# A change to a kernel

A Trainium2 kernel in Tile for eight cores. Each change is traced through the code before it is run; then its result is given, and at the end why.

## The inputs

From the reference program:

~~~python
kernel_name = 'mk_adaln_d2_jaxref_r8_9ef1ff'
~~~

The reference program's inputs, by name, type and shape, before any split over the cores:

~~~text
L0_attn_x: bfloat16 [2, 1024, 128]
L0_attn_Wq: bfloat16 [128, 128]
L0_attn_bq: bfloat16 [128]
L0_attn_Wl: bfloat16 [128, 32]
L0_attn_bl: bfloat16 [32]
L0_attn_Wk: bfloat16 [32, 128]
L0_attn_bk: bfloat16 [128]
L0_attn_Wv: bfloat16 [32, 128]
L0_attn_bv: bfloat16 [128]
L0_attn_Wo: bfloat16 [128, 128]
L0_attn_bo: bfloat16 [128]
L0_ffn_router_w: bfloat16 [8, 128]
L0_ffn_w1_w: bfloat16 [8, 512, 128]
L0_ffn_w1_b: bfloat16 [8, 512]
L0_ffn_w2_w: bfloat16 [8, 128, 512]
L0_ffn_w2_b: bfloat16 [8, 128]
L0_ffn_wg_w: bfloat16 [8, 512, 128]
L0_ffn_wg_b: bfloat16 [8, 512]
L0_c: bfloat16 [2, 128]
L0_wmod: bfloat16 [128, 768]
L1_attn_Wq: bfloat16 [128, 128]
L1_attn_bq: bfloat16 [128]
L1_attn_Wk: bfloat16 [128, 128]
L1_attn_bk: bfloat16 [128]
L1_attn_Wv: bfloat16 [128, 128]
L1_attn_bv: bfloat16 [128]
L1_attn_Wo: bfloat16 [128, 128]
L1_attn_bo: bfloat16 [128]
L1_ffn_shared_w1: bfloat16 [512, 128]
L1_ffn_shared_w2: bfloat16 [128, 512]
L1_ffn_experts_w1: bfloat16 [8, 512, 128]
L1_ffn_experts_w2: bfloat16 [8, 128, 512]
L1_ffn_gate_w: bfloat16 [8, 128]
L1_c: bfloat16 [2, 128]
L1_wmod: bfloat16 [128, 768]
~~~

## The kernel

This version passes the check below.

~~~python
import math
from concourse import mybir
import concourse.bass as bass
from concourse.kernels.custom_comms.mesh import tile_mesh_allgather_device
F32 = mybir.dt.float32
BF = mybir.dt.bfloat16
ACT = mybir.ActivationFunctionType
ALU = mybir.AluOpType
AX = mybir.AxisListType
GROUPS = [list(range(8))]
H = 16
SCALE = 8 ** -0.5
LIMIT = 60.0
NA = 4
I32 = mybir.dt.int32
def input_shard_spec():
    return {
        "L0_attn_x": ("core_a", None, None),
        "L0_c": ("core_a", None),
        "L1_c": ("core_a", None),
    }
def kernel(tc, ins, outs):
    nc = tc.nc
    V, S, P, T = nc.vector, nc.scalar, nc.gpsimd, nc.tensor
    out = outs[0]
    with tc.sbuf_pool(name="sb", bufs=1) as sb, \
            tc.sbuf_pool(name="wk", bufs=2) as wk, \
            tc.psum_pool(name="psc", bufs=2) as psc, \
            tc.psum_pool(name="psb", bufs=2) as psb, \
            tc.psum_pool(name="psm", bufs=2) as psm:
        EN = mybir.EngineType
        zz = sb.tile([128, 512], BF, name="zz")
        idb = sb.tile([128, 128], BF, name="idb")
        idf = sb.tile([128, 128], F32, name="idf")
        hm = sb.tile([128, H], F32, name="hm")
        hmb16 = sb.tile([128, H], BF, name="hmb16")
        ones = sb.tile([1, 512], BF, name="ones")
        epst = sb.tile([128, 1], F32, name="epst")
        vx = sb.tile([128, 8, H, 9], BF, name="vx")
        P.memset(epst[:], 1e-5)
        mh = sb.tile([128, 1], F32, name="mh")
        P.memset(mh[:], -0.5)
        tiny = sb.tile([128, 1], F32, name="tiny")
        P.memset(tiny[:], 1e-30)
        ee = sb.tile([128, 1], F32, name="ee")
        P.memset(ee[:], math.e)
        P.memset(idb[:], 0.0)
        P.affine_select(out=idb[:], in_=idb[:], pattern=[[-1, 128]], compare_op=ALU.not_equal,
                        fill=1.0, base=0, channel_multiplier=1)
        P.memset(hm[:], 1.0)
        P.affine_select(out=hm[:], in_=hm[:], pattern=[[-8, H]], compare_op=ALU.is_ge,
                        fill=0.0, base=0, channel_multiplier=1)
        P.affine_select(out=hm[:], in_=hm[:], pattern=[[8, H]], compare_op=ALU.is_ge,
                        fill=0.0, base=7, channel_multiplier=-1)
        hms = sb.tile([128, H], F32, name="hms")
        P.tensor_scalar(hms[:], hm[:], SCALE, None, ALU.mult)
        def load(name, shape, eng, view=None, dst=None):
            t = dst
            if t is None:
                t = sb.tile(shape, BF, name="w_" + name)
                t = t[:]
            src = ins[name]
            if view == "col":
                src = src[:].unsqueeze(1)
            elif view == "cT":
                src = src[0:1, :].rearrange("o d -> d o")
            elif len(src.shape) == 1:
                src = src[:].unsqueeze(0)
            else:
                src = src[:, :]
            eng.dma_start(out=t, in_=src)
            return t
        SQ, AQ, PQ = nc.sync, nc.scalar, nc.gpsimd
        xk = sb.tile([128, 8, 128], BF, name="xk")
        xsrc = ins["L0_attn_x"][0].rearrange("(p t) d -> p t d", p=128)
        SQ.dma_start(out=xk[:], in_=xsrc)
        cT = [load("L0_c", [128, 1], AQ, "cT"), None]
        wmod = [load("L0_wmod", [128, 768], AQ), None]
        tc.keep_in_program_order(S.preload_act_table_set("natural_log_exp_and_others"))
        Wl0 = load("L0_attn_Wl", [128, 32], SQ)
        Wkv0 = sb.tile([32, 2, 128], BF, name="Wkv0")
        load("L0_attn_Wk", None, SQ, dst=Wkv0[:, 0, :])
        load("L0_attn_Wv", None, SQ, dst=Wkv0[:, 1, :])
        Wq0 = load("L0_attn_Wq", [128, 128], SQ)
        bq0 = load("L0_attn_bq", [128, 1], SQ, "col")
        bl0 = load("L0_attn_bl", [32, 1], SQ, "col")
        bv0 = load("L0_attn_bv", [128, 1], SQ, "col")
        Wo0 = load("L0_attn_Wo", [128, 128], SQ)
        bo0 = load("L0_attn_bo", [1, 128], SQ)
        rw0 = load("L0_ffn_router_w", [8, 128], SQ)
        cT[1] = load("L1_c", [128, 1], SQ, "cT")
        wmod[1] = load("L1_wmod", [128, 768], SQ)
        P.memset(vx[:, :, :, 8:9], 1.0)
        P.memset(idf[:], 0.0)
        P.affine_select(out=idf[:], in_=idf[:], pattern=[[-1, 128]], compare_op=ALU.not_equal,
                        fill=1.0, base=0, channel_multiplier=1)
        wgT = sb.tile([128, 1, 4096], BF, name="wgT")
        w1T = sb.tile([128, 1, 4096], BF, name="w1T")
        w2T = sb.tile([128, 4, 1024], BF, name="w2T")
        v1T = sb.tile([128, 1, 4608], BF, name="v1T")
        v2T = sb.tile([128, 4, 1152], BF, name="v2T")
        tr = SQ.dma_start_transpose
        tr(out=wgT[:], in_=ins["L0_ffn_wg_w"][:, :, :].rearrange("e f d -> (e f) d"))
        tr(out=w1T[:], in_=ins["L0_ffn_w1_w"][:, :, :].rearrange("e f d -> (e f) d"))
        tr(out=w2T[:], in_=ins["L0_ffn_w2_w"][:, :, :].rearrange("e d f -> (e d) f"))
        tr(out=v1T[:, :, 0:512], in_=ins["L1_ffn_shared_w1"][:, :])
        tr(out=v1T[:, :, 512:4608], in_=ins["L1_ffn_experts_w1"][:, :, :].rearrange("e f d -> (e f) d"))
        tr(out=v2T[:, :, 0:128], in_=ins["L1_ffn_shared_w2"][:, :])
        tr(out=v2T[:, :, 128:1152], in_=ins["L1_ffn_experts_w2"][:, :, :].rearrange("e d f -> (e d) f"))
        mods = [None, None]
        def modulation(l):
            e = sb.tile([128, 1], F32, name=f"ce{l}")
            S.activation(e[:], cT[l], ACT.Exp, scale=-1.0)
            yield
            V.tensor_scalar(e[:], e[:], 1.0, None, ALU.add)
            yield
            V.reciprocal(e[:], e[:])
            yield
            scf = sb.tile([128, 1], F32, name=f"scf{l}")
            V.tensor_tensor(scf[:], cT[l], e[:], ALU.mult)
            yield
            sc = sb.tile([128, 2], BF, name=f"sc{l}")
            V.tensor_copy(sc[:, 0:1], scf[:])
            yield
            V.tensor_tensor(sc[:, 1:2], scf[:], sc[:, 0:1], ALU.subtract)
            yield
            pm = psm.tile([128, 4, 2], F32, name="pm", tag="m")
            for i, ch in enumerate((0, 1, 3, 4)):
                T.matmul(pm[:, i, :], wmod[l][:, ch * 128:(ch + 1) * 128], sc[:], start=True, stop=True)
            yield
            mcol = sb.tile([128, 4], F32, name=f"mcol{l}")
            V.reduce_sum(mcol[:], pm[:], axis=AX.X)
            yield
            V.tensor_scalar(mcol[:].rearrange("p (a b) -> p a b", b=2)[:, :, 1], mcol[:].rearrange("p (a b) -> p a b", b=2)[:, :, 1],
                            1.0, None, ALU.add)
            mods[l] = (mcol, sc)
            yield
        def gates(l):
            mcol, sc = mods[l]
            scb = sb.tile([128, 2, 128], BF, name=f"scb{l}")
            V.tensor_copy(scb[:], sc[:].unsqueeze(2).to_broadcast([128, 2, 128]))
            yield
            pg = psm.tile([128, 2, 128], F32, name="pg", tag="m")
            for i, ch in enumerate((2, 5)):
                for j in range(2):
                    T.matmul(pg[:, i, :], scb[:, j, :], wmod[l][:, ch * 128:(ch + 1) * 128],
                             start=(j == 0), stop=(j == 1))
            gr = sb.tile([128, 2, 128], F32, name=f"gr{l}")
            V.tensor_copy(gr[:], pg[:])
            sg = sb.tile([128, 2, 128], F32, name=f"sg{l}")
            V.tensor_scalar(sg[:], gr[:], 0.0, 2.0, ALU.is_ge, ALU.mult)
            mg = sb.tile([128, 2, 128], F32, name=f"mg{l}")
            V.scalar_tensor_tensor(mg[:], gr[:], -1.0, gr[:], ALU.mult, ALU.max)
            V.tensor_scalar(mg[:], mg[:], 0.25, None, ALU.max)
            gab = sb.tile([128, 2, 128], F32, name=f"gab{l}")
            V.scalar_tensor_tensor(gab[:], sg[:], -1.0, mg[:], ALU.add, ALU.mult)
            mods[l] = (mcol, gab)
        st = sb.tile([128, 8, 6], F32, name="st0")
        mv = sb.tile([128, 8, 2], F32, name="mv0")
        r0 = sb.tile([128, 8], F32, name="r0")
        xnT = sb.tile([128, 8, 128], BF, name="xnT")
        kts = [sb.tile([128, 512], BF, name=f"kT{i}") for i in range(2)]
        xf = xnT[:].rearrange("p a b -> p (a b)")
        def warm(n):
            for _ in range(n):
                w = psc.tile([128, 512], F32, name="warm", tag="sc")
                T.matmul(w[:], zz[:, 0:128], zz[:], start=True, stop=True)
        nb = sb.tile([128, 8], F32, name="nb0")
        def stats(h):
            for i in range(h * 4, h * 4 + 4):
                V.bn_stats(st[:, i, :], xk[:, i, :])
                yield
            for i in range(h * 4, h * 4 + 4):
                V.bn_aggr(mv[:, i, :], st[:, i, :])
            sl = slice(h * 4, h * 4 + 4)
            S.activation(r0[:, sl], mv[:, sl, 1], ACT.Ln, bias=epst[:])
            S.activation(r0[:, sl], r0[:, sl], ACT.Exp, scale=-0.5)
            yield
        def normed(i, eng):
            xn = wk.tile([128, 128], BF, name="xn", bufs=8)
            if eng is S:
                S.activation(xn[:], xk[:, i, :], ACT.Identity, scale=r0[:, i:i + 1], bias=nb[:, i:i + 1])
            else:
                eng.tensor_scalar(xn[:], xk[:, i, :], mv[:, i, 0:1], r0[:, i:i + 1], ALU.subtract, ALU.mult)
            return xn
        region = tc.manual_schedule(engines={EN.PE, EN.DVE, EN.Activation})
        with region:
            V.memset(zz[:], 0.0)
            warm(6)
            pidp = nc.tensor.partition_id()
            own = nc.tensor.snap((pidp % 4) * 128)
            pidv = nc.vector.partition_id()
            V.memset(ones[:], 1.0)
            V.tensor_copy(hmb16[:], hm[:])
            warm(2)
            m0 = modulation(0)
            s0 = stats(0)
            for _ in range(5):
                next(m0)
                next(s0)
            next(m0)
            next(m0)
            pwl = psm.tile([32, 128], BF, name="pwl", tag="m")
            T.transpose(pwl[:], Wl0, idb[:])
            warm(2)
            wlT = sb.tile([32, 128], BF, name="wlT")
            wkv = sb.tile([128, 2, 128], BF, name="wkv")
            wq = sb.tile([128, 128], BF, name="wq")
            s1 = stats(1)
            next(s1)
            next(s1)
            next(s1)
            V.scalar_tensor_tensor(nb[:, 0:4], mv[:, 0:4, 0], -1.0, r0[:, 0:4], ALU.mult, ALU.mult)
            xns = [normed(0, P), normed(1, V), normed(2, S), normed(3, S)]
            V.tensor_copy(wlT[:], pwl[:])
            next(s1)
            next(s1)
            next(m0)
            next(m0)
            pkv = psm.tile([128, 256], F32, name="pkvw", tag="m")
            T.matmul(pkv[:], wlT[:], Wkv0[:].rearrange("p a b -> p (a b)"), start=True, stop=True)
            px0 = psb.tile([128, 4, 128], BF, name="px", tag="ptx")
            for t in range(4):
                T.transpose(px0[:, t, :], xns[t][:], idb[:])
            mcol0 = mods[0][0]
            V.tensor_scalar(wkv[:].rearrange("p a b -> p (a b)"), pkv[:], mcol0[:, 1:2], None, ALU.mult)
            S.copy(xnT[:, 0:4, :], px0[:])
            V.scalar_tensor_tensor(nb[:, 4:8], mv[:, 4:8, 0], -1.0, r0[:, 4:8], ALU.mult, ALU.mult)
            V.tensor_scalar(wq[:], Wq0, mcol0[:, 1:2], None, ALU.mult)
            sab = sb.tile([128, 1], BF, name="sab")
            V.tensor_copy(sab[:], mcol0[:, 0:1])
            xns = [normed(4, V), normed(5, V), normed(6, V), normed(7, S)]
            pcq = psm.tile([128, 1], F32, name="pcq", tag="m")
            T.matmul(pcq[:], Wq0, sab[:], start=True, stop=True)
            cq = sb.tile([128, 1], F32, name="cq")
            V.tensor_tensor(cq[:], pcq[:], bq0, ALU.add)
            pk0 = psc.tile([128, 512], F32, name="pk", tag="sc")
            T.matmul(pk0[:], wkv[:, 0, :], xf[:, 0:512], start=True, stop=True)
            S.copy(kts[0][:], pk0[:])
            qT = sb.tile([128, 2, 128], BF, name="qT")
            def project_q(s):
                p = psm.tile([128, 128], F32, name="pq", tag="m")
                T.matmul(p[:], wq[:], xf[:, bass.ds(own + s * 512, 128)], start=True, stop=True)
                return p
            pq0 = project_q(0)
            pvs = [psb.tile([128, 4, H, 8], F32, name="pvv", tag="ptx")]
            for i in range(4):
                T.matmul(pvs[0][:, i].rearrange("p h d -> p (h d)"), xnT[:, i, :], wkv[:, 1, :], start=True, stop=True)
            px1 = psb.tile([128, 4, 128], BF, name="px", tag="ptx")
            for t, xn in enumerate(xns):
                T.transpose(px1[:, t, :], xn[:], idb[:])
            S.copy(xnT[:, 4:8, :], px1[:])
            qms = {}
            def mask_q(h, s0=0, s1=2):
                t = sb.tile([128, s1 - s0, 128], BF, name=f"qm{h}_{s0}")
                V.tensor_scalar(t[:], qT[:, s0:s1, :], hm[:, h:h + 1], None, ALU.mult)
                for s in range(s0, s1):
                    qms[s, h] = t[:, s - s0, :]
            def scores(s, h, sc=None, js=range(8)):
                if sc is None:
                    sc = psc.tile([128, 8, 128], F32, name="sc", tag="sc")
                for j in js:
                    T.matmul(sc[:, j, :], kts[j // 4][:, (j % 4) * 128:(j % 4) * 128 + 128], qms[s, h],
                             start=True, stop=True)
                return sc
            for h in range(2):
                t = sb.tile([128, 128], BF, name=f"qa{h}")
                V.tensor_scalar(t[:], pq0[:], cq[:], hms[:, h:h + 1], ALU.add, ALU.mult)
                qms[0, h] = t[:]
            V.tensor_scalar(qT[:, 0, :], pq0[:], cq[:], SCALE, ALU.add, ALU.mult)
            scs = [scores(0, 0, js=range(4))]
            pk1 = psm.tile([128, 512], F32, name="pk", tag="m")
            T.matmul(pk1[:], wkv[:, 0, :], xf[:, 512:1024], start=True, stop=True)
            scs.append(scores(0, 1, js=range(4)))
            V.tensor_copy(kts[1][:], pk1[:])
            pts = [wk.tile([128, 8, 128], BF, name="pt", bufs=3) for _ in range(2)]
            for h in range(2):
                S.activation(pts[h][:, 0:4, :], scs[h][:, 0:4, :], ACT.Exp)
            mask_q(2, 0, 1)
            pq1 = project_q(1)
            pvs.append(psb.tile([128, 4, H, 8], F32, name="pvv", tag="ptx"))
            for i in range(4):
                T.matmul(pvs[1][:, i].rearrange("p h d -> p (h d)"), xnT[:, 4 + i, :], wkv[:, 1, :], start=True, stop=True)
            for h in range(2):
                scores(0, h, scs[h], range(4, 8))
                S.activation(pts[h][:, 4:8, :], scs[h][:, 4:8, :], ACT.Exp)
            scs.append(scores(0, 2, scs[0]))
            V.tensor_copy(vx[:, 0:4, :, 0:8], pvs[0][:])
            V.tensor_copy(vx[:, 4:8, :, 0:8], pvs[1][:])
            V.tensor_scalar(qT[:, 1, :], pq1[:], cq[:], SCALE, ALU.add, ALU.mult)
            for h in range(3, 5):
                mask_q(h)
            def masks():
                for h in range(5, H):
                    mask_q(h)
                    if h > 5 or h % 2:
                        yield
                for h in range(3):
                    mask_q(h, 1)
                yield
            w2b = load("L0_ffn_w2_b", [8, 128], PQ)
            Wq1 = load("L1_attn_Wq", [128, 128], PQ)
            Wk1 = load("L1_attn_Wk", [128, 128], PQ)
            Wv1 = load("L1_attn_Wv", [128, 128], PQ)
            Wo1 = load("L1_attn_Wo", [128, 128], PQ)
            bq1 = load("L1_attn_bq", [1, 128], PQ)
            bk1 = load("L1_attn_bk", [1, 128], PQ)
            bv1 = load("L1_attn_bv", [1, 128], PQ)
            bo1 = load("L1_attn_bo", [1, 128], PQ)
            rw1 = load("L1_ffn_gate_w", [8, 128], PQ)
            bgr = sb.tile([128, 128], BF, name="bgr")
            P.memset(bgr[:], 0.0)
            PQ.dma_start(out=bgr[0:32, :], in_=ins["L0_ffn_wg_b"][:, :].rearrange("e (c f) -> (e c) f", f=128))
            b1r = sb.tile([128, 128], BF, name="b1r")
            P.memset(b1r[:], 0.0)
            PQ.dma_start(out=b1r[0:32, :], in_=ins["L0_ffn_w1_b"][:, :].rearrange("e (c f) -> (e c) f", f=128))
            x1 = [sb.tile([128, 128], F32, name=f"x1{i}") for i in range(2)]
            h2f = [sb.tile([128, 128], F32, name=f"h2f{i}") for i in range(2)]
            h2a = sb.tile([128, 128], BF, name="h2a")
            h2b = sb.tile([128, 2, 128], BF, name="h2b")
            gate0 = [sb.tile([128, 8], F32, name=f"gate0{i}") for i in range(2)]
            oTs = [sb.tile([128, 128], BF, name=f"oT{i}") for i in range(2)]
            on = sb.tile([128, 2, H, 8], BF, name="on")
            flag = sb.tile([1, 1], I32, name="flag")
            late = {}
            def mod_T(x, mcol, ca, hf, s, early=False):
                st = wk.tile([128, 6], F32, name="mst")
                mv = wk.tile([128, 2], F32, name="mmv")
                V.bn_stats(st[:], x)
                V.bn_aggr(mv[:], st[:])
                r = wk.tile([128, 1], F32, name="mr")
                V.tensor_scalar(r[:], mv[:, 1:2], 1e-5, None, ALU.add)
                P.tensor_tensor(r[:], r[:], mh[:], ALU.pow)
                yield
                xn = wk.tile([128, 128], F32, name="mxn")
                V.tensor_scalar(xn[:], x, mv[:, 0:1], r[:], ALU.subtract, ALU.mult)
                yield
                p = psm.tile([128, 128], F32, name="pmt", tag="m")
                T.transpose(p[:], xn[:], idf[:])
                if not early:
                    yield
                    S.activation(h2b[:, s, :], p[:], ACT.Identity, scale=mcol[:, ca + 1:ca + 2], bias=mcol[:, ca:ca + 1])
                V.tensor_scalar(hf, p[:], mcol[:, ca + 1:ca + 2], mcol[:, ca:ca + 1], ALU.mult, ALU.add)
                if early:
                    P.tensor_copy(h2a[:], hf)
                    P.tensor_copy(h2b[:, s, :], hf)
                yield
            def route(hf, rTt, gate, renorm, early=False):
                p = psm.tile([128, 8], F32, name="pr", tag="m")
                T.matmul(p[:], hf, rTt[:], start=True, stop=True)
                lg = wk.tile([128, 8], F32, name="lg")
                V.tensor_copy(lg[:], p[:])
                m8 = wk.tile([128, 8], F32, name="m8")
                V.max(m8[:], lg[:])
                ex = wk.tile([128, 8], F32, name="ex")
                sm = wk.tile([128, 1], F32, name="sm")
                V.tensor_scalar(ex[:], lg[:], m8[:, 0:1], None, ALU.subtract)
                if early:
                    yield
                    S.activation(ex[:], ex[:], ACT.Exp)
                elif renorm:
                    th = wk.tile([128, 8], F32, name="th")
                    S.activation(th[:], ex[:], ACT.Tanh, scale=0.5)
                    V.tensor_scalar(ex[:], th[:], -1.0, 1.0, ALU.mult, ALU.add)
                    V.reciprocal(ex[:], ex[:])
                    V.scalar_tensor_tensor(ex[:], th[:], 1.0, ex[:], ALU.add, ALU.mult)
                else:
                    P.tensor_tensor(ex[:], ee[:].to_broadcast([128, 8]), ex[:], ALU.pow)
                yield
                mk = wk.tile([128, 8], F32, name="mk")
                V.scalar_tensor_tensor(mk[:], lg[:], m8[:, 1:2], ex[:], ALU.is_ge, ALU.mult)
                V.reduce_sum(sm[:], (mk if renorm else ex)[:], axis=AX.X)
                if not early:
                    yield
                V.reciprocal(sm[:], sm[:])
                if not early:
                    yield
                V.tensor_scalar(gate, mk[:], sm[:], None, ALU.mult)
            def normalise(po, s):
                rl = wk.tile([128, H], F32, name="rl")
                V.reciprocal(rl[:], po[:, :, 8])
                V.tensor_tensor(on[:, s], po[:, :, 0:8], rl[:].unsqueeze(2).to_broadcast([128, H, 8]), ALU.mult)
            def attn_out(s, early=False):
                pt2 = psm.tile([128, 128], BF, name="pot", tag="m")
                T.transpose(pt2[:], on[:, s].rearrange("p h d -> p (h d)"), idb[:])
                oT = oTs[s]
                V.tensor_copy(oT[:], pt2[:])
                yield
                pw = psm.tile([128, 128], F32, name="pw", tag="m")
                T.matmul(pw[:], oT[:], late["Wog0"][:], start=True, stop=False)
                T.matmul(pw[:], ones[:, 0:128], late["bog0"][:], start=False, stop=True)
                if not early:
                    yield
                V.tensor_tensor(x1[s][:], pw[:], xk[:, bass.ds((pidv % 4) + 4 * s, 1), :].rearrange("p o d -> p (o d)"), ALU.add)
                yield from mod_T(x1[s][:], mcol0, 2, h2f[s][:], s, early)
                yield from route(h2f[s][:], late["rT0"], gate0[s][:], False, early)
            def rT(rw, nm):
                p = psm.tile([128, 8], BF, name="prt", tag="m")
                T.transpose(p[:], rw, idb[0:8, 0:8])
                t = sb.tile([128, 8], F32, name=nm)
                V.tensor_copy(t[:], p[:])
                return t
            def scale(w2, n, l):
                gb = sb.tile([128, 128], BF, name=f"gb16{l}")
                V.tensor_copy(gb[:], mods[l][1][:, 1, :])
                yield
                for c in range(4):
                    w = w2[:, c, :].rearrange("p (e d) -> p e d", d=128)
                    V.tensor_tensor(w, w, gb[:].unsqueeze(1).to_broadcast([128, n, 128]), ALU.mult)
                    yield
            def scales():
                yield from scale(w2T, 8, 0)
                yield from scale(v2T, 9, 1)
            def side():
                yield
                [*gates(0)]
                gab = mods[0][1]
                late["Wog0"] = wg = sb.tile([128, 128], BF, name="wog0")
                V.tensor_tensor(wg[:], Wo0, gab[:, 0, :], ALU.mult)
                sq = sb.tile([128, 1280], BF, name="sq")
                P.tensor_tensor(sq[:, 0:256], qT[:].rearrange("p a b -> p (a b)"), qT[:].rearrange("p a b -> p (a b)"), ALU.mult)
                for i in range(2):
                    P.tensor_tensor(sq[:, 256 + i * 512:768 + i * 512], kts[i][:], kts[i][:], ALU.mult)
                yield
                p = psm.tile([32, 1], F32, name="plat", tag="m")
                T.matmul(p[:], Wl0, sab[:], start=True, stop=True)
                lat0 = sb.tile([32, 1], BF, name="lat0")
                V.tensor_tensor(lat0[:], p[:], bl0, ALU.add)
                yield
                yield
                p = psm.tile([128, 1], F32, name="pcv", tag="m")
                T.matmul(p[:], Wkv0[:, 1, :], lat0[:], start=True, stop=True)
                cv = sb.tile([128, 1], BF, name="cv")
                V.tensor_tensor(cv[:], p[:], bv0, ALU.add)
                yield
                p = psm.tile([1, 128], F32, name="pcb", tag="m")
                T.matmul(p[:], cv[:], Wo0, start=True, stop=True)
                br = sb.tile([1, 128], F32, name="br")
                V.tensor_tensor(br[:], p[:], bo0, ALU.add)
                late["bog0"] = bg = sb.tile([1, 128], BF, name="bog0")
                V.tensor_tensor(bg[:], br[:], gab[0:1, 0, :], ALU.mult)
                yield
                mx = sb.tile([H, 3], F32, name="mx")
                for i, (a, n) in enumerate(((0, 256), (256, 512), (768, 512))):
                    p = psm.tile([H, n], F32, name="pb", tag="m")
                    T.matmul(p[:], hmb16[:], sq[:, a:a + n], start=True, stop=True)
                    V.reduce_max(mx[:, i:i + 1], p[:], axis=AX.X)
                    yield
                V.tensor_tensor(mx[:, 1:2], mx[:, 1:2], mx[:, 2:3], ALU.max)
                V.tensor_tensor(mx[:, 0:1], mx[:, 0:1], mx[:, 1:2], ALU.mult)
                yield
                p = psm.tile([1, H], F32, name="pbt", tag="m")
                T.transpose(p[:], mx[:, 0:1], idf[0:H, 0:H])
                b1 = sb.tile([1, 1], F32, name="bnd")
                V.reduce_max(b1[:], p[:], axis=AX.X)
                V.tensor_scalar(flag[:], b1[:], LIMIT * LIMIT, None, ALU.is_lt)
                m1 = modulation(1)
                for _ in range(6):
                    next(m1)
                yield
                [*m1]
                yield
                g1 = gates(1)
                next(g1)
                yield
                [*g1]
                gab = mods[1][1]
                late["Wog1"] = wg = sb.tile([128, 128], BF, name="wog1")
                V.tensor_tensor(wg[:], Wo1, gab[:, 0, :], ALU.mult)
                late["bog1"] = bg = sb.tile([1, 128], BF, name="bog1")
                V.tensor_tensor(bg[:], bo1, gab[0:1, 0, :], ALU.mult)
                yield
                late["rT0"] = rT(rw0, "rT0")
                w2bg = sb.tile([8, 128], BF, name="w2bg")
                late["w2bg"] = w2bg
                V.tensor_tensor(w2bg[:], w2b, mods[0][1][0:8, 1, :], ALU.mult)
                yield
                late["rT1"] = rT(rw1, "rT1")
                yield
                late["bcol"] = bcol = sb.tile([128, 2, 32], F32, name="bcol")
                for i, t in enumerate((bgr, b1r)):
                    p = psm.tile([128, 32], BF, name="pbc", tag="m")
                    T.transpose(p[:], t[0:32, :], idb[0:32, 0:32])
                    V.tensor_copy(bcol[:, i, :], p[:])
                    yield
            def chain_a():
                yield
                yield
                for _ in attn_out(0, True):
                    yield
                    yield
            units = [(e, 0, 0) for e in range(NA)] + [(e, 1, 0) for e in range(NA)]
            units += [(e, 2, c) for e in range(NA, 8) for c in (0, 2)]
            gls, pls, hhs = {}, {}, {}
            def gl_bias(i):
                return units[i][1] < 2 or units[i][2] == 0
            def po_(i):
                return 512 if units[i][1] < 2 and i % 2 and i > 1 else 0
            def pl_bias(i):
                return i < NA
            def up(i, alloc=True, gl=True, pl=True):
                e, k, c = units[i]
                n = 256 if k == 2 else 128
                h2 = h2a[:] if k == 0 else h2b[:, 1, :] if k == 1 else h2b[:].rearrange("p a b -> p (a b)")
                m = 512 // n
                def mm(dst, w, b, c, m, bias):
                    if bias:
                        T.matmul(dst, b[:], idb[:, e * 4 + c:e * 4 + c + m].unsqueeze(2).to_broadcast([128, m, n]),
                                 start=True, stop=False)
                    for q in range(m):
                        f0 = e * 512 + (c + q) * 128
                        T.matmul(dst[:, q * n:q * n + n], w[:, 0, f0:f0 + 128], h2, start=not bias,
                                 stop=not bias or q == m - 1)
                if alloc and gl:
                    gls[i] = psb.tile([128, 512], F32, name="pgl", tag="ptx")
                if alloc and pl:
                    share = c or po_(i)
                    pls[i] = pls[i - 1] if share else psc.tile([128, 1024], F32, name="pl", tag="sc")
                if gl:
                    mm(gls[i][:], wgT, bgr, c, m, gl_bias(i))
                if pl and c == 0:
                    mm(pls[i][:, po_(i):po_(i) + 4 * n], w1T, b1r, 0, 4, pl_bias(i))
            groups = [(s, h) for s in range(2) for h in range(H)]
            pos = []
            extra = [masks(), side()]
            for g, (s, h) in enumerate(groups):
                if h == 0:
                    po = psb.tile([128, H, 9], F32, name="po", tag="ptx")
                    pos.append(po)
                if g < 2:
                    pt = pts[g]
                else:
                    pt = wk.tile([128, 8, 128], BF, name="pt", bufs=3)
                    S.activation(pt[:], scs[g][:], ACT.Exp)
                if g == 1:
                    scs.append(scores(*groups[3], scs[1]))
                elif 0 < g < 30:
                    scs.append(scores(*groups[g + 2]))
                elif g == 30:
                    up(0)
                for j in range(8):
                    T.matmul(po[:, h, :], pt[:, j, :], vx[:, j, h, :], start=(j == 0), stop=(j == 7))
                if h == H - 1:
                    normalise(po, s)
                    if s == 0:
                        extra.append(chain_a())
                        extra.append(scales())
                for x in list(extra):
                    next(x, None)
                if g == 22:
                    safe = nc.values_load(flag[0:1, 0:1], min_val=0, max_val=1)
        with tc.If(safe == 0):
            vxf = vx[:].rearrange("p j h d -> p j (h d)")
            onf = on[:].rearrange("p s h d -> p (s h d)")
            sc = pls[0]
            po = psm.tile([128, 9], F32, name="pof", tag="m")
            pp = psm.tile([128, 8, 128], BF, name="ppf", tag="m")
            for s in range(2):
                with tc.For_i(0, H) as h:
                    qh = wk.tile([128, 128], BF, name="qh")
                    V.tensor_scalar(qh[:], qT[:, s, :], hm[:, bass.ds(h, 1)], None, ALU.mult)
                    for j in range(2):
                        T.matmul(sc[:, j * 512:j * 512 + 512], qh[:], kts[j][:], start=True, stop=True)
                    m = wk.tile([128, 1], F32, name="fm_")
                    V.reduce_max(m[:], sc[:], axis=AX.X)
                    V.tensor_scalar(m[:], m[:], -1.0, None, ALU.mult)
                    pe = wk.tile([128, 8, 128], BF, name="pt", bufs=3)
                    S.activation(pe[:].rearrange("p a b -> p (a b)"), sc[:], ACT.Exp, bias=m[:])
                    for j in range(8):
                        T.transpose(pp[:, j, :], pe[:, j, :], idb[:])
                    pt = wk.tile([128, 8, 128], BF, name="pt", bufs=3)
                    V.tensor_copy(pt[:], pp[:])
                    for j in range(8):
                        T.matmul(po[:, 0:9], pt[:, j, :], vxf[:, j, bass.ds(h * 9, 9)], start=(j == 0), stop=(j == 7))
                    rf = wk.tile([128, 1], F32, name="rf")
                    V.reciprocal(rf[:], po[:, 8:9])
                    V.tensor_scalar(onf[:, bass.ds(h * 8 + s * 128, 8)], po[:, 0:8], rf[:], None, ALU.mult)
            for _ in attn_out(0, True):
                pass
            up(0, False)
        Wog1, bog1, rT1, bcol = late["Wog1"], late["bog1"], late["rT1"], late["bcol"]
        gT = [sb.tile([8, 128], BF, name=f"gT{i}") for i in range(2)]
        acc = [sb.tile([128, 128], F32, name=f"acc{i}") for i in range(2)]
        accp = [sb.tile([128, 128], F32, name=f"accp{i}") for i in range(2)]
        def bias2():
            for s in range(2):
                p = psm.tile([8, 128], F32, name="pgt", tag="m")
                T.transpose(p[:], gate0[s][:], idf[:])
                V.tensor_copy(gT[s][:], p[:])
                yield
            for s in range(2):
                p = psm.tile([128, 128], F32, name="pb2", tag="m")
                T.matmul(p[:], gT[s][:], late["w2bg"][:], start=True, stop=True)
                V.tensor_tensor(acc[s][:], p[:], x1[s][:], ALU.add)
                P.tensor_tensor(accp[s][:], accp[s][:], acc[s][:], ALU.add)
                yield
        peo = {}
        x2 = sb.tile([128, 2, 128], F32, name="x2")
        def down(i):
            e, k, c = units[i]
            if k == 2 and c == 0:
                return
            for s in (0, 1) if k == 2 else (k,):
                o = s * 128 if k == 2 else 0
                peo[i, s] = p = psm.tile([128, 128], F32, name="peo", tag="m")
                for q in range(4):
                    T.matmul(p[:], hhs[i][:, q, o:o + 128], w2T[:, q, e * 128:(e + 1) * 128],
                             start=(q == 0), stop=(q == 3))
        def gated(i):
            e = units[i][0]
            for s in range(2):
                if (i, s) not in peo:
                    continue
                p = peo[i, s]
                g = gate0[s][:, e:e + 1]
                if e == 7:
                    V.scalar_tensor_tensor(x2[:, s, :], p[:], g, accp[s][:], ALU.mult, ALU.add)
                elif e == 0:
                    S.activation(accp[s][:], p[:], ACT.Copy, scale=g)
                else:
                    t = wk.tile([128, 128], F32, name="dn", bufs=4)
                    S.activation(t[:], p[:], ACT.Copy, scale=g)
                    P.tensor_tensor(accp[s][:], accp[s][:], t[:], ALU.add)
        mcol1, gab1 = mods[1]
        with tc.manual_schedule(engines={EN.PE, EN.DVE, EN.Activation, EN.Pool}):
            chain_b = attn_out(1)
            bias = bias2()
            up(1, gl=False)
            next(chain_b)
            up(1, pl=False)
            next(chain_b)
            hooks = {(0, 1): [chain_b], (1, 1): [chain_b], (2, 0): [chain_b], (2, 1): [chain_b], (3, 1): [chain_b],
                     (5, 1): [chain_b] * 3, (8, 2): [bias], (9, 2): [bias], (11, 2): [bias], (12, 2): [bias]}
            def hook(i, j):
                for x in hooks.get((i, j), ()):
                    next(x, None)
            ys = {}
            def gelu(i):
                e, k, c = units[i]
                ys[i] = y = wk.tile([128, 512], BF, name="y", bufs=4)
                n = 256 if k == 2 else 128
                if gl_bias(i):
                    S.activation(y[:], gls[i][:], ACT.Gelu)
                else:
                    for q in range(2):
                        b = e * 4 + c + q
                        S.activation(y[:, q * n:q * n + n], gls[i][:, q * n:q * n + n], ACT.Gelu, bias=bcol[:, 0, b:b + 1])
            for i, (e, k, c) in enumerate(units):
                if i not in ys:
                    gelu(i)
                y, n = ys[i], 256 if k == 2 else 128
                hook(i, 0)
                hhs[i] = hhs[i - 1] if c else wk.tile([128, 4, n], BF, name=f"hh{n}", bufs=5 if k < 2 else 4)
                if pl_bias(i):
                    V.tensor_tensor(hhs[i][:].rearrange("p a b -> p (a b)"), pls[i][:, po_(i):po_(i) + 512], y[:], ALU.mult)
                else:
                    for q in range(512 // n):
                        b = e * 4 + c + q
                        V.scalar_tensor_tensor(hhs[i][:, c + q, :], pls[i][:, po_(i) + (c + q) * n:po_(i) + (c + q) * n + n],
                                               bcol[:, 1, b:b + 1], y[:, q * n:q * n + n], ALU.add, ALU.mult)
                        hook(i, 2 + q)
                if i == 2:
                    gelu(3)
                hook(i, 1)
                if i > 2:
                    gated(i - 3)
                if i > 1:
                    down(i - 2)
                if i + 2 < len(units):
                    up(i + 2)
            n = len(units)
            gated(n - 3)
            down(n - 1)
            gated(n - 1)
            hmb = hm[:].unsqueeze(2).to_broadcast([128, H, 8])
            v1 = sb.tile([128, 2, 129], BF, name="v1")
            P.memset(v1[:], 1.0)
            evr = sb.tile([128, 8, 9], F32, name="evr")
            pay = sb.tile([128, 9], F32, name="pay")
            def flat(t):
                return t[:].rearrange("p a b -> p (a b)")
            def rows(p, w, h, bias):
                T.matmul(flat(p), ones[:, 0:128], bias.unsqueeze(1).to_broadcast([1, 2, 128]), start=True, stop=False)
                yield
                for s in range(2):
                    T.matmul(p[:, s, :], h[s][:], w, start=False, stop=(s == 1))
                yield
            tc.keep_in_program_order(S.preload_act_table_set("natural_log_exp_and_others"))
            pk1 = psm.tile([128, 2, 128], F32, name="pk1", tag="m")
            pv1 = psm.tile([128, 2, 128], F32, name="pv1", tag="m")
            warm(8)
            st = sb.tile([128, 2, 6], F32, name="n3st")
            mv = sb.tile([128, 2, 2], F32, name="n3mv")
            r = sb.tile([128, 2], F32, name="n3r")
            for s in range(2):
                V.bn_stats(st[:, s, :], x2[:, s, :])
            for s in range(2):
                V.bn_aggr(mv[:, s, :], st[:, s, :])
            S.activation(r[:], mv[:, :, 1], ACT.Ln, bias=epst[:])
            S.activation(r[:], r[:], ACT.Exp, scale=-0.5)
            kk = None
            h3 = []
            for s in range(2):
                xn = sb.tile([128, 128], F32, name=f"n3xn{s}")
                V.tensor_scalar(xn[:], x2[:, s, :], mv[:, s, 0:1], r[:, s:s + 1], ALU.subtract, ALU.mult)
                p = psb.tile([128, 128], F32, name="pt3", tag="ptx")
                T.transpose(p[:], xn[:], idf[:])
                h = sb.tile([128, 128], BF, name=f"h3{s}")
                if s == 0:
                    S.activation(h[:], p[:], ACT.Identity, scale=mcol1[:, 1:2], bias=mcol1[:, 0:1])
                    kk, vv = rows(pk1, Wk1, h3, bk1), rows(pv1, Wv1, h3, bv1)
                    next(kk)
                    next(vv)
                else:
                    V.tensor_scalar(h[:], p[:], mcol1[:, 1:2], mcol1[:, 0:1], ALU.mult, ALU.add)
                h3.append(h)
            next(kk)
            next(vv)
            pq1 = psc.tile([128, 256], F32, name="pq1", tag="sc")
            T.matmul(pq1[:], bq1, ones[:, 0:256], start=True, stop=False)
            for s in range(2):
                T.matmul(pq1[:, s * 128:s * 128 + 128], Wq1, h3[s][:], start=False, stop=(s == 1))
            w = psc.tile([128, 512], F32, name="warm", tag="sc")
            for _ in range(3):
                T.matmul(w[:], zz[:, 0:128], zz[:], start=True, stop=True)
            def feat(nm, p):
                t = sb.tile([128, 256], F32, name=nm + "e")
                u = sb.tile([128, 256], F32, name=nm + "r")
                f = sb.tile([128, 256], BF, name=nm)
                S.activation(t[:], p, ACT.Exp)
                S.activation(u[:], p, ACT.Relu)
                yield f
                V.scalar_tensor_tensor(f[:], t[:], 1.0, u[:], ALU.min, ALU.add)
                yield
            fk, fq = feat("kf", flat(pk1)), feat("qf", pq1[:])
            kf = next(fk)
            V.tensor_copy(v1[:, :, 0:128], pv1[:])
            qf = next(fq)
            next(fk)
            pkv = psm.tile([128, 129], F32, name="pkv", tag="m")
            for s in range(2):
                T.matmul(pkv[:], kf[:, s * 128:s * 128 + 128], v1[:, s, :], start=(s == 0), stop=(s == 1))
            bd = sb.tile([128, H, 8], F32, name="bd")
            V.tensor_tensor(bd[:], pkv[:, 0:128].rearrange("p (h m) -> p h m", h=H), hmb, ALU.mult)
            V.tensor_copy(pay[:, 8:9], pkv[:, 128:129])
            V.reduce_sum(pay[:, 0:8], bd[:].rearrange("p h m -> p m h"), axis=AX.X)
            next(fq)
            tile_mesh_allgather_device(tc, evr[:], pay[:], "R p f -> S p R f", replica_groups=GROUPS)
            warm(6)
            kvs = sb.tile([128, 9], F32, name="kvs")
            V.reduce_sum(kvs[:], evr[:, bass.ds((pidv // 4) * 4, 4), :].rearrange("p r f -> p f r"), axis=AX.X)
            kvd = sb.tile([128, H, 8], BF, name="kvd")
            kvn = sb.tile([128, H, 8], BF, name="kvn")
            V.tensor_scalar(kvd[:], hmb, kvs[:, 8:9], None, ALU.mult)
            V.tensor_tensor(kvn[:], kvs[:, 0:8].unsqueeze(1).to_broadcast([128, H, 8]), hmb, ALU.mult)
            pden = psb.tile([128, 256], F32, name="pden", tag="ptx")
            pnum = psb.tile([128, 256], F32, name="pnum", tag="ptx")
            T.matmul(pden[:], flat(kvd), qf[:], start=True, stop=True)
            T.matmul(pnum[:], flat(kvn), qf[:], start=True, stop=True)
            dm = sb.tile([128, 256], F32, name="dm")
            S.activation(dm[:], pden[:], ACT.Ln, bias=tiny[:])
            S.activation(dm[:], dm[:], ACT.Exp, scale=-1.0)
            tc.keep_in_program_order(S.preload_act_table_set("silu_and_others"))
            pws, x3, h4f, h4b, mvs, rs = [], [], [], [], [], []
            for s in range(2):
                pw = psm.tile([128, 128], F32, name="pw1", tag="m")
                T.matmul(pw[:], ones[:, 0:128], bog1[:], start=True, stop=False)
                pws.append(pw)
            warm(3)
            for s in range(2):
                o = sb.tile([128, 128], BF, name=f"oT1{s}")
                V.scalar_tensor_tensor(o[:], dm[:, s * 128:s * 128 + 128], 1e6, pnum[:, s * 128:s * 128 + 128],
                                       ALU.min, ALU.mult)
                T.matmul(pws[s][:], o[:], Wog1[:], start=False, stop=True)
            warm(7)
            for s in range(2):
                x = sb.tile([128, 128], F32, name=f"x3{s}")
                V.tensor_tensor(x[:], pws[s][:], x2[:, s, :], ALU.add)
                st = sb.tile([128, 6], F32, name=f"n4st{s}")
                mv = sb.tile([128, 2], F32, name=f"n4mv{s}")
                r = sb.tile([128, 1], F32, name=f"n4r{s}")
                V.bn_stats(st[:], x[:])
                V.bn_aggr(mv[:], st[:])
                V.tensor_scalar(r[:], mv[:, 1:2], 1e-5, None, ALU.add)
                P.tensor_tensor(r[:], r[:], mh[:], ALU.pow)
                x3.append(x)
                mvs.append(mv)
                rs.append(r)
            p4 = []
            for s in range(2):
                xn = sb.tile([128, 128], F32, name=f"n4xn{s}")
                V.tensor_scalar(xn[:], x3[s][:], mvs[s][:, 0:1], rs[s][:], ALU.subtract, ALU.mult)
                p = psb.tile([128, 128], F32, name="pt4", tag="ptx")
                T.transpose(p[:], xn[:], idf[:])
                b = sb.tile([128, 128], BF, name=f"h4b{s}")
                S.activation(b[:], p[:], ACT.Identity, scale=mcol1[:, 3:4], bias=mcol1[:, 2:3])
                p4.append(p)
                h4b.append(b)
            gate1 = sb.tile([128, 2, 8], F32, name="gate1")
            def route1():
                for s in range(2):
                    f = sb.tile([128, 128], F32, name=f"h4f{s}")
                    V.tensor_scalar(f[:], p4[s][:], mcol1[:, 3:4], mcol1[:, 2:3], ALU.mult, ALU.add)
                    h4f.append(f)
                p = psm.tile([128, 2, 8], F32, name="pr1", tag="m")
                for s in range(2):
                    T.matmul(p[:, s, :], h4f[s][:], rT1[:], start=True, stop=True)
                lg, m8, d, mk = [sb.tile([128, 2, 8], F32, name="r1" + n) for n in ("lg", "m8", "d", "mk")]
                md = sb.tile([128, 2, 1], F32, name="r1md")
                V.tensor_copy(lg[:], p[:])
                for s in range(2):
                    V.max(m8[:, s, :], lg[:, s, :])
                V.tensor_tensor(md[:], m8[:, :, 0:1], m8[:, :, 1:2], ALU.add)
                V.tensor_tensor(mk[:], lg[:], m8[:, :, 1:2].to_broadcast([128, 2, 8]), ALU.is_ge)
                V.scalar_tensor_tensor(d[:], md[:].to_broadcast([128, 2, 8]), -0.5, lg[:], ALU.mult, ALU.add)
                S.activation(d[:], d[:], ACT.Tanh)
                V.tensor_scalar(mk[:], mk[:], 0.5, None, ALU.mult)
                V.scalar_tensor_tensor(gate1[:], d[:], 1.0, mk[:], ALU.add, ALU.mult)
            pairs = [(0, 1), (2, 3), (4, 5), (6, 7), (8,)]
            work = [(s, pr) for s in range(2) for pr in pairs]
            acc1 = sb.tile([128, 2, 2, 128], F32, name="acc1")
            yb = sb.tile([128, 2, 128], BF, name="yb")
            def up1(s, pr):
                ph = psc.tile([128, len(pr), 4, 128], F32, name="ph", tag="sc")
                for i, e in enumerate(pr):
                    for c in range(4):
                        f0 = e * 512 + c * 128
                        T.matmul(ph[:, i, c, :], v1T[:, 0, f0:f0 + 128], h4b[s][:], start=True, stop=True)
                hs = wk.tile([128, len(pr), 4, 128], BF, name="hs1", bufs=4)
                S.activation(hs[:], ph[:], ACT.Silu)
                return hs
            def down1(s, pr, hs):
                for i, e in enumerate(pr):
                    p = psm.tile([128, 128], F32, name="peo1", tag="m") if e % 2 else \
                        psb.tile([128, 128], F32, name="peo2", tag="ptx")
                    for c in range(4):
                        T.matmul(p[:], hs[:, i, c, :], v2T[:, c, e * 128:(e + 1) * 128],
                                 start=(c == 0), stop=(c == 3))
                    a, g = acc1[:, s, e % 2, :], gate1[:, s, e - 1:e]
                    if e == 0:
                        V.tensor_tensor(a, p[:], x3[s][:], ALU.add)
                    elif e == 1:
                        V.tensor_scalar(a, p[:], g, None, ALU.mult)
                    else:
                        V.scalar_tensor_tensor(yb[:, s, :] if e == 8 else a, p[:], g, a, ALU.mult, ALU.add)
                    if e == 7:
                        V.tensor_tensor(acc1[:, s, 0, :], acc1[:, s, 0, :], a, ALU.add)
            hss = [up1(*work[0]), up1(*work[1])]
            route1()
            for i, w in enumerate(work):
                if i + 2 < len(work):
                    hss.append(up1(*work[i + 2]))
                down1(*w, hss[i])
        every = sb.tile([128, 2, 8, 128], BF, name="every")
        ov = out[:, :, :].rearrange("b (p s q) d -> p b s (q d)", q=4, p=128)
        for s in range(2):
            tile_mesh_allgather_device(tc, every[:, s], yb[:, s, :], "R p f -> S p R f", replica_groups=GROUPS)
        for s in range(2):
            nc.sync.dma_start(out=ov[:, :, s, :], in_=every[:, s].rearrange("p (b q) d -> p b (q d)", b=2))
~~~

## The check

Each version is built for the chip and then run in the instruction-level simulator with its race detector on. The run must end, and the outputs must be finite and agree with the reference within bounds. A version can fail by a data race, a semaphore race, a deadlock, NaN or inf, wrong values, a read of memory that it has not written, or a refusal by the build. The simulator fills memory that was never written with NaN and refuses most reads of bytes that still belong to an earlier tile. Tile gives a tile its slot at its first write; tiles of one tag take their slots in the order in which the code first writes them, while other ready work may be reordered; a deadlock over slots is found when the kernel is built.

## Change 1, to the kernel above

~~~diff
--- before.py
+++ after.py
@@ -586,12 +586,13 @@
             for s in range(2):
                 p = psm.tile([8, 128], F32, name="pgt", tag="m")
                 T.transpose(p[:], gate0[s][:], idf[:])
-                V.tensor_copy(gT[s][:], p[:])
+                S.copy(gT[s][:], p[:])
                 yield
             for s in range(2):
                 p = psm.tile([128, 128], F32, name="pb2", tag="m")
                 T.matmul(p[:], gT[s][:], late["w2bg"][:], start=True, stop=True)
-                V.tensor_tensor(acc[s][:], p[:], x1[s][:], ALU.add)
+                S.copy(acc[s][:], p[:])
+                P.tensor_tensor(accp[s][:], accp[s][:], x1[s][:], ALU.add)
                 P.tensor_tensor(accp[s][:], accp[s][:], acc[s][:], ALU.add)
                 yield
         peo = {}
@@ -630,7 +631,7 @@
             up(1, pl=False)
             next(chain_b)
             hooks = {(0, 1): [chain_b], (1, 1): [chain_b], (2, 0): [chain_b], (2, 1): [chain_b], (3, 1): [chain_b],
-                     (5, 1): [chain_b] * 3, (8, 2): [bias], (9, 2): [bias], (11, 2): [bias], (12, 2): [bias]}
+                     (5, 1): [chain_b] * 3, (8, 9): [bias], (9, 9): [bias], (11, 9): [bias], (12, 9): [bias]}
             def hook(i, j):
                 for x in hooks.get((i, j), ()):
                     next(x, None)
@@ -664,6 +665,7 @@
                 hook(i, 1)
                 if i > 2:
                     gated(i - 3)
+                hook(i, 9)
                 if i > 1:
                     down(i - 2)
                 if i + 2 < len(units):
~~~

### Trace

1. The hunks in order:
 - `bias2`, first loop: the evacuation of `pgt` (PSUM, tag "m", [8,128] F32) into `gT[s]` (BF) moves from V to S.
 - `bias2`, second loop: `acc[s]` becomes an S copy of `pb2`. P adds `x1[s]` to `accp[s]`, then `acc[s]`.
 - `hooks`: the four bias entries move from j=2 to j=9, still i = 8, 9, 11, 12.
 - Loop: `hook(i, 9)` sits after `gated(i - 3)` and before `down(i - 2)`.

2. Does each bias step run once? `bias2` has four yields, and four hooks advance it. The other hook calls use j = 0, 1 and `2 + q`. For i<8, q reaches at most 3 (j=5); for i>=8, n=256 gives q = 0, 1 (j=2, 3). None equals 9, and no key (i,2) remains. `hook(i, 9)` is unconditional, so i = 8, 9, 11, 12 give gT[0], gT[1], pb2 for s=0, pb2 for s=1, in the old order.

3. Are the inputs written? `gate0[1]` and `x1[1]` come from `chain_b`. Its yields are two in `attn_out`, four in `mod_T` and three in `route`, so ten nexts finish it. The calls are 2 before the loop, 5 up to i=3, and 3 at i=5: ten. Both are written by i=5. `gate0[0]` and `x1[0]` come from `chain_a`, unchanged, with the fallback's `attn_out(0, True)`. `late["w2bg"]` is set in `side`.

4. Are the operands legal? `S.copy` reads PSUM F32 and writes SBUF, BF for gT and F32 for acc; neither is a narrow PSUM write. The P adds take `accp`, `x1` and `acc`, all SBUF [128,128] F32, so Pool touches no PSUM. Shapes match: gT is [8,128] from [8,128], and pb2 is [128,128]. The kernel already runs `ACT.Copy` between Gelus, and the Trainium skill's ScalarE page puts copy in every table set.

5. Could `accp[s]` be read before its first write, or overwritten later? e=0 writes it through `S.activation(accp[s][:], ...)`. That is unit 0 for s=0, in `gated(0)` at i=3, and unit 4 for s=1, in `gated(4)` at i=7. The new additions come at i=11 and i=12, later in trace. The S write precedes the P read-modify-write as a tracked dependency. The e=7 reader is unit 15, through `gated(n - 1)` after the loop; V reads accp after all of it. Unit 14 has no `peo`. So x1 and bias are included.

6. Does the sum change? Old: accp += (p + x1). New: accp += x1, then += p. Only fp32 rounding differs.

7. Two successive P adds work on one accp, and Q7 cores do not order one another across partitions. Here each core reads the same partitions that it wrote, and the framework tracks the read-after-write as well. The second add also waits for S's acc write.

8. Tag "m" has two slots; can the move close a cycle?
 - i=7: `gated(4)` frees down(4)'s tile, then down(5) allocates.
 - i=8: `gated(5)` reads peo[5]; pgt takes down(4)'s slot; down(6) takes down(5)'s, whose S read was issued before.
 - i=9: `gated(6)`; pgt takes the slot freed by S.copy at i=8; down(7) takes down(6)'s.
 - i=10: `gated(7)`; down(8) returns (c==0).
 - i=11: gated(8) finds nothing; pb2 takes one slot; down(9) takes two tiles, the second reusing pb2's after its S.copy.
 - i=12: `gated(9)` reads both, then pb2 takes the first; down(10) returns.
 - i=13: down(11) needs peo[9,1]'s slot and pb2's, both read by S at i=12.
 Every PE wait for a slot here targets an S read earlier in program order, and the PSUM tile of that read comes from earlier PE work.

9. Does the S queue stall against others? At i=8, S runs gelu(8), the gated copy, then the gT copy; the last waits for a PE transpose placed before down(6) and up(10). Its inputs are complete. Tag "dn" (4 slots) is released by P adds. P's new wait at i=11 is on S.copy at i=11, ahead of any i=12 dn write by S. No back edge forms.

10. PSUM conflicts: S reads pgt or pb2 in its own bank while PE writes other tiles. PE returns to that bank only through slot release, which now waits for S. `gT[s]` is read by a matmul at i=11 or 12, after a tracked S write.

11. Nothing failing was found. The riskiest access is P's add of `x1` into `accp` at i=11 and 12. It is closed by the e=0 write in `gated` at i=3 and 7, and by the final V read only at unit 15. Forecast: the version passes.

Verdict before the run: it passes the check (chance of passing: 95 in 100).

### Result

The version passed the check.

## Why change 1 passed

A near version deadlocked:

~~~text
concourse.bass_interp.DeadlockException: Deadlock detected!
Tile pb2_1637 (needed by I-1638, InstMatmult from kernel.py::593) is waiting for a slot of tag 'm' of pool 'psm' (bufs=2); all of that tag's slots are held by peo_1620, peo_1625.
If the tiles on a line above must be live at the same time, raise bufs= for their tag or give some of them another tag.
Core 0, ins I-1639, InstTensorCopy from kernel.py::594 deadlocked waiting for instruction I-1638, InstMatmult from kernel.py::593 to complete in instruction I-1639
Core 0, ins I-1641, InstTensorTensor from kernel.py::596 deadlocked waiting for instruction I-1639, InstTensorCopy from kernel.py::594 to complete in instruction I-1641
[cut]
~~~

From that version to this one:

~~~diff
--- before.py
+++ after.py
@@ -632,5 +632,5 @@
             next(chain_b)
             hooks = {(0, 1): [chain_b], (1, 1): [chain_b], (2, 0): [chain_b], (2, 1): [chain_b], (3, 1): [chain_b],
-                     (5, 1): [chain_b] * 3, (8, 2): [bias], (9, 2): [bias], (11, 2): [bias], (12, 2): [bias]}
+                     (5, 1): [chain_b] * 3, (8, 9): [bias], (9, 9): [bias], (11, 9): [bias], (12, 9): [bias]}
             def hook(i, j):
                 for x in hooks.get((i, j), ()):
@@ -666,4 +666,5 @@
                 if i > 2:
                     gated(i - 3)
+                hook(i, 9)
                 if i > 1:
                     down(i - 2)
~~~

The weak point is tag "m" of `psm`, with two slots, at i = 12. `down(9)` at i = 11 writes `peo[9, 0]` and `peo[9, 1]`, which fill both slots. Only the S copies in `gated(9)`, called at i = 12, read and so free them.

In the near version, hook (12, 2) runs inside the V loop, before `gated(i - 3)`. The `pb2` matmul on PE then needs a slot that `gated(9)` must free. `S.copy(acc[s][:], p[:])` needs that matmul and stands on S ahead of `gated(9)`, and S keeps program order in this block. That closes the cycle. The message shows the slot half of it: `pb2_1637`, needed by I-1638, waits while `peo_1620` and `peo_1625` hold the tag, and copy I-1639 waits for I-1638. The message does not name the unit, and its printed part does not show the S copies of `gated(9)`. The count over the code gives both: only at i = 12 does a `pb2` meet two `peo` tiles whose reads come later on S, and they are those of unit 9.

With `hook(i, 9)` after `gated(i - 3)`, both reads stand on S ahead of the copy, so a slot frees first.

The old kernel had hook (12, 2) too, but `V.tensor_tensor` read `pb2` there, and V does not hold back `gated(9)` on S.

The rule comes from the code and the message: the reads that free a slot must not stand behind, on an in-order engine, an instruction that needs it.

The trace in hindsight. The forecast was right. Step 8 decided it: it recounted tag "m" trip by trip and found at i = 12 that `gated(9)` reads both tiles before `pb2` takes a slot. Step 9 added the S order. Recounted: ten nexts finish `chain_b`, four hooks advance `bias2`, and `down(8)` and `down(10)` return without a tile. The result settles the doubts about slots, about the `accp` sum within the check's bounds, and about the Pool adds in the simulator; the chip was not run. No step rested on left-out lines.

To carry over. When the evacuation of a PSUM tile moves to another engine, list the tiles that hold its tag at each trip and check that the reads freeing them stand ahead of the moved copy on that engine's in-order queue.
